# A change to a kernel

A Trainium2 kernel in raw Bass. Each change is traced through the code before it is run; then its result is given, and at the end why.

## The inputs

The reference program's inputs, by name, type and shape:

~~~text
L0_attn_x: float32 [8, 256, 128]
L0_attn_Wq: float32 [128, 128]
L0_attn_bq: float32 [128]
L0_attn_Wk: float32 [128, 128]
L0_attn_bk: float32 [128]
L0_attn_Wv: float32 [128, 128]
L0_attn_bv: float32 [128]
L0_attn_Wo: float32 [128, 128]
L0_attn_bo: float32 [128]
L0_ffn_router_w: float32 [8, 128]
L0_ffn_router_bias: float32 [8]
L0_ffn_sw1: float32 [128, 256]
L0_ffn_sw3: float32 [128, 256]
L0_ffn_sw2: float32 [256, 128]
L0_ffn_ew1: float32 [8, 128, 128]
L0_ffn_ew2: float32 [8, 128, 128]
~~~

## The kernel

This version passes the check below. Parts that the changes do not touch are left out, as marked.

~~~python
from contextlib import ExitStack
import numpy as np
import concourse.bass as bass
from concourse import mybir
F32 = mybir.dt.float32
F32R = mybir.dt.float32r
ALU = mybir.AluOpType
ACT = mybir.ActivationFunctionType
AX = mybir.AxisListType
P = 128
NB, S = 8, 256
H, HD = 16, 8
TOK = NB * S
NTILE = TOK // P
GT = 512
NG = TOK // GT
TPG = GT // P
QT = S // P
NAB, NPAIR = 2, 8
HPS = 4
SPB = H // HPS
NSTEP = NB * SPB
NRING = 2
NMAX = 3
LEAD = 6
NSLOT = 4
NE = 8
PIECES = 16
NSH = 2
NHB = 3
VW = HD + 1
ROW0 = HD * NAB
ZERO_ROW = 96
SCALE = float(np.float32(1.0) / np.sqrt(np.float32(HD)))
EPS = 1e-5
SPLIT = 512 + NE * P + 256
W1, W3, E1, W2, E2, RW = 0, 256, 512, 512 + NE * P, 512 + NE * P + 256, 512 + 2 * NE * P + 256
WCOLS = RW + NE
def build_layer(nc, x, w_attn, b_rows, w_ffn, out):
    ctx = ExitStack()
    with ctx:
        def sb(name, shape, dt=F32):
            return ctx.enter_context(nc.sbuf_tensor(name, shape, dt))
        def sem(name):
            return ctx.enter_context(nc.semaphore(name))
        gate_dram = nc.dram_tensor("gate_scratch", (NE, TOK), F32, kind="Internal").ap()
        wa_all = sb("wa", [P, 4 * P + 3])
        wa = wa_all[:, 0:4 * P].rearrange("p (w d) -> p w d", w=4)
        bqkv = wa_all[:, 4 * P:]
        brow = sb("brow", [P, P + NE])
        bo_all = sb("bo_all", [P, P])
        wf = sb("wf", [P, RW])
        rw = sb("rw", [P, NE])
        wf_hi = sb("wf_hi", [P, RW], F32R)
        rw_parts = sb("rw_parts", [P, 2, NE], F32R)
        ident = sb("ident", [P, P])
        earlier = sb("earlier", [P, NE, NE])
        minus_half = sb("minus_half", [P, TPG])
        zero_col = sb("zero_col", [P, 1])
        one_rows = sb("one_rows", [2, 1, S], F32R)
        xs = sb("xs", [P, NTILE, P])
# ... lines 62 to 67 left out
        qstack = sb("qstack", [P, NSLOT, NPAIR, S], F32R)
        kstack = sb("kstack", [P, NSLOT, NAB, NPAIR, S], F32R)
# ... lines 70 to 93 left out
        picked = sb("picked", [P, TPG, NE])
        den = sb("den", [P, TPG])
        den_ok = sb("den_ok", [P, TPG])
        den_inv = sb("den_inv", [P, TPG])
        equal_share = sb("equal_share", [P, TPG])
        comb = sb("comb", [P, TPG, NE])
        comb_t = sb("comb_t", [NE, 2, S])
        sh_hi = kstack[:, 0, :, :, :].rearrange("p a r q -> p (a r q)").rearrange("p (j t) -> p j t", j=NSH)
        sh_lo = kstack[:, 1, :, :, :].rearrange("p a r q -> p (a r q)").rearrange("p (j t) -> p j t", j=NSH)
        gates = [kstack[:, 2 + i, :, :, :].rearrange("p a r q -> p (a r q)").rearrange("p (e t) -> p e t", e=NE).bitcast(F32)
                 for i in range(2)]
        ffn = probs_mem[:, :].rearrange("p (n t) -> p n t", n=8)
        act_out, hid, acc_t = ffn[:, 0:2, :], ffn[:, 2:2 + NHB, :], ffn[:, 5, :]
        res2 = ffn[:, 6, :].rearrange("p (t d) -> p t d", t=TPG)
        stats2 = ffn[:, 7, 0:6 * TPG].rearrange("p (t n) -> p t n", t=TPG)
        mv2 = ffn[:, 7, 64:64 + 2 * TPG].rearrange("p (t n) -> p t n", t=TPG)
        rstd2 = ffn[:, 7, 128:128 + TPG]
        ring = [ctx.enter_context(nc.psum_tensor(f"ring{i}", [P, 512], F32)) for i in range(NRING)]
        max_bank = [ctx.enter_context(nc.psum_tensor(f"max_bank{i}", [P, 512], F32)) for i in range(NMAX)]
        pv_bank = ctx.enter_context(nc.psum_tensor("pv_bank", [P, 512], F32))
        misc_bank = [ctx.enter_context(nc.psum_tensor(f"misc_bank{i}", [P, 512], F32)) for i in range(2)]
        pro_bank = ring + misc_bank
        shared_bank = [max_bank[0:2], ring[0:2]]
# ... lines 117 to 120 left out
        ident_set, rows_set, zero_set, earlier_set = sem("ident_set"), sem("rows_set"), sem("zero_set"), sem("earlier_set")
# ... lines 122 to 126 left out
        first_q_loaded = sem("first_q_loaded")
        ones_loaded = [sem(f"ones_loaded{i}") for i in range(NSLOT)]
        stack_loaded = [sem(f"stack_loaded{i}") for i in range(NSLOT)]
        shift_loaded = [sem(f"shift_loaded{i}") for i in range(2)]
        max_scores, max_taken, top_split = sem("max_scores"), sem("max_taken"), sem("top_split")
        scores_made, probs_made, pv_made, pv_taken = sem("scores_made"), sem("probs_made"), sem("pv_made"), sem("pv_taken")
        misc_made, misc_act, misc_dve = sem("misc_made"), sem("misc_act"), sem("misc_dve")
        dve_chain, pool_chain = sem("dve_chain"), sem("pool_chain")
        xb_made, stats_made, rstd_made, y_made, yt_hi_made = (
            sem("xb_made"), sem("stats_made"), sem("rstd_made"), sem("y_made"), sem("yt_hi_made"))
        route_dve, route_pool = sem("route_dve"), sem("route_pool")
        gate_stored, gates_loaded = (
            [sem(f"{n}{i}") for i in range(2)] for n in ("gate_stored", "gates_loaded"))
        rw_split, w_hi_made, w_split = sem("rw_split"), sem("w_hi_made"), sem("w_split")
        up_made, act_made, hid_made, hi_made, down_made = (
            sem("up_made"), sem("act_made"), sem("hid_made"), sem("hi_made"), sem("down_made"))
        lo_made = [sem("lo_made_even"), sem("lo_made_odd")]
        acc_taken, fin_made, fin_stats, fin_rstd, fin_out = (
            sem("acc_taken"), sem("fin_made"), sem("fin_stats"), sem("fin_rstd"), sem("fin_out"))
        out_stored = sem("out_stored")
        UP0 = NSTEP
        EX0 = UP0 + NG * NSH
        NEX = NG * NE
        NHID = NG * NSH + NEX
        LAG = 2
        LAST = EX0 + NEX + LAG + 9
        HALVES = [(t, half) for t in range(-LEAD, LAST) for half in range(2)]
        jobs = {h: [] for h in HALVES}
        PRO = [(k, g) for g in range(NG) for k in ("xT", "k", "q", "v")] + [("bo", 0)]
# ... lines 156 to 158 left out
        PRE = 10
        for n in range(PRE, len(PRO)):
            jobs[(n - PRE + 1) // 2 - LEAD, (n - PRE + 1) % 2].append(("project", n))
        for b in range(NB):
            jobs[SPB * b - 2, 0].append(("shift", b))
            first = SPB * (b + 1)
            when = {"norm": 2, "attT": 3, "wo": 4, "y": 5, "yT": 7}
            if b == NB - 1:
                when = {"norm": 1, "attT": 3, "wo": 5, "y": 9, "yT": 11}
            for kind, half_tick in when.items():
                jobs[first + half_tick // 2, half_tick % 2].append((kind, b))
            late = b // 2 == NG - 1
            router = 2 * EX0 if late else 2 * first + (9 if b < 2 else 8)
            jobs[router // 2, router % 2].append(("router", b))
            if b % 2:
                for kind, n in (("route0", 1), ("sig", 2), ("route1", 3), ("route2", 4), ("route3", 6),
                                ("rank", 8), ("route4", 9), ("den", 10), ("route5", 11)):
                    n = router + n * (2 if late else 1)
                    jobs[n // 2, n % 2].append((kind, b // 2))
                comb_tick = {NG - 1: EX0 + 16, NG - 2: EX0 + 1}.get(b // 2, router // 2 + 7)
                for i in range(2):
                    jobs[comb_tick, i].append(("combT", b - 1 + i))
        for g in range(NG):
            jobs[max(UP0 + 1, EX0 + NE * (g - 1)), 1].append(("load gates", g))
        for n in range(NG * NSH):
            jobs[UP0 + n, 1].append(("hidden", n))
        for m in range(NEX):
            jobs[EX0 + m, 0].append(("hidden", NG * NSH + m))
            jobs[EX0 + m + LAG, 1].append(("down", m))
            if m % NE == NE - 1:
                g = m // NE
                for kind, i in (("accT", 0), ("finT", 1), ("rstd2", 2), ("norm2", 7)):
                    jobs[EX0 + m + LAG + 1 + i, 0].append((kind, g))
        def step(t):
            return 0 <= t < NSTEP
        PRO_TAKER = {(k, g): "dve" if k == "bo" or k in ("q", "k") and g < 2 else "act" for k, g in PRO}
        PRO_READ = {"act": pro_act, "dve": pro_dve}
        pro_taken = {u: sum(PRO_TAKER[w] == PRO_TAKER[u] for w in PRO[:n + 1]) for n, u in enumerate(PRO)}
        hi_order = [u for u in PRO if u[0] in ("q", "k")]
        def wait_pro(eng, u):
            eng.wait_ge(PRO_READ[PRO_TAKER[u]], pro_taken[u])
        def wait_hi(eng, u):
            eng.wait_ge(qk_hi_made, hi_order.index(u) + 1)
        TAKER = {"shift": "act", "norm": "dve",
                 "attT": "act", "wo": "dve", "yT": "dve", "router": "act", "combT": "act"}
        MISC_READ = {"act": misc_act, "dve": misc_dve}
# ... lines 205 to 207 left out
        def heads_of(i):
            n, k = divmod(i % SPB, 2)
            return [(n, 2 * j + k) for j in range(HPS)]
        def misc_of(u):
            return misc_bank[made[u] % 2]
        def wait_taken(eng, u):
            eng.wait_ge(MISC_READ[TAKER[u[0]]], taken[u])
        def wait_parts(eng, i, g, lo):
            u = ("qk"[i], g)
            if not lo:
                wait_hi(eng, u)
            elif g < 2:
                wait_pro(eng, u)
            else:
                eng.wait_ge(qk_lo_made, hi_order.index(u) - 3)
        def wait_stack(eng, b):
            s = b % NSLOT
            eng.wait_ge(stack_loaded[s], 16 * (9 * (b // NSLOT + 1) + 2 * (b // NSLOT) - (3 if s == 0 else 0)))
            if b == 0:
                eng.wait_ge(first_q_loaded, 16 * 3)
        def link(eng, chain, count, ins):
            count[0] += 1
            ins.then_inc(chain, 1)
            eng.wait_ge(chain, count[0])
        def hidden_parts(n):
            g, j = divmod(n, NSH)
            return sh_hi[:, j, tokens(g)], sh_lo[:, j, tokens(g)]
        def lo_by_dve(n):
            return n % 2 == 0 or n == NG * NSH - 1
        def tokens(g):
            return slice(g * GT, (g + 1) * GT)
        def tiles(g):
            return slice(g * TPG, (g + 1) * TPG)
        def stack_q(eng, b):
            g, t0 = b // 2, b % 2 * S
            eng.wait_ge(q_cleared[b % NSLOT], 1)
            for i, part in enumerate((0, 0, 1)):
                wait_parts(eng, 0, g, part)
                r = 32 * i + ROW0
                eng.dma_start(qstack[r:r + NAB * HD, b % NSLOT, :, :].bitcast(F32),
                              parts[g][:, 0, part, t0:t0 + S].bitcast(F32)).then_inc(
                                  stack_loaded[b % NSLOT] if b else first_q_loaded, 16)
        block = ctx.enter_context(nc.Block())
        @block.sync
        def _(sp):
            xg = x.rearrange("b (t p) d -> p (b t) d", p=P)
            outg = out.rearrange("b (t p) d -> p (b t) d", p=P)
            sp.dma_start(xs[:, tiles(0), :], xg[:, tiles(0), :]).then_inc(x_loaded[0], 16)
            for g in range(1, NG):
                sp.dma_start(xs[:, tiles(g), :], xg[:, tiles(g), :]).then_inc(x_loaded[g], 16)
            sp.dma_start(brow[:, :], b_rows.to_broadcast([P, P + NE])).then_inc(brow_loaded, 16)
            def move(dst, src):
                return sp.dma_start(dst.bitcast(F32), src.bitcast(F32))
            def ones(b):
                sp.wait_ge(rows_set, 1)
                sp.wait_ge(k_cleared[b], 1)
                for ab in range(NAB):
                    move(kstack[32 * ab:32 * ab + 2, b, ab, :, :],
                         one_rows[:, :, :].to_broadcast([2, NPAIR, S])).then_inc(ones_loaded[b], 16)
            def stack(b):
                s, g, t0 = b % NSLOT, b // 2, (b % 2) * S
                if b < NSLOT:
                    ones(b)
                else:
                    sp.wait_ge(scores_made, 4 * SPB * (b - NSLOT + 1))
                    for r in (0, 32):
                        move(qstack[r:r + 2, s, :, :], kstack[ZERO_ROW:ZERO_ROW + 2, s, 0, :, :]).then_inc(stack_loaded[s], 16)
                for i, part in ((0, 0), (2, 0), (1, 1)):
                    wait_parts(sp, 1, g, part)
                    for ab in range(NAB):
                        r = 32 * i + ROW0 + HD * ab
                        move(kstack[r:r + HD, s, ab, :, :],
                             parts[g][64 * ab:64 * ab + 64, 1, part, t0:t0 + S]).then_inc(stack_loaded[s], 16)
                if b:
                    stack_q(sp, b)
            def load_gates(g):
                if g < 2:
                    sp.wait_ge(scores_made, 4 * NSTEP)
                else:
                    sp.wait_ge(hid_made, NG * NSH + NE * (g - 1))
                for i in range(2):
                    sp.wait_ge(gate_stored[i], 16 * (g + 1))
                src = gate_dram.rearrange("(o e) t -> o e t", o=1)[:, :, tokens(g)]
                sp.dma_start(gates[g % 2], src.to_broadcast([P, NE, GT])).then_inc(gates_loaded[g % 2], 16)
            for b in range(3):
                stack(b)
            for tick, half in HALVES:
                for kind, b in jobs[tick, half]:
                    if kind == "shift":
                        wait_taken(sp, (kind, b))
                        for ab in range(NAB):
                            move(qstack[32 * ab:32 * ab + 2, b % NSLOT, :, :],
                                 top_rows[16 * ab:16 * ab + 16, b % 2, :]).then_inc(shift_loaded[b % 2], 16)
                        if b == 0:
                            stack(3)
                    if kind == "combT":
                        wait_taken(sp, (kind, b))
                        sp.dma_start(gate_dram[:, b * S:(b + 1) * S], comb_t[:, b % 2, :]).then_inc(gate_stored[b % 2], 16)
                    if kind == "norm2":
                        sp.wait_ge(fin_out, b + 1)
                        sp.dma_start(outg[:, tiles(b), :], xs[:, tiles(b), :]).then_inc(out_stored, 16)
                    if kind == "load gates":
                        load_gates(b)
                if half and step(tick) and tick % SPB == 3 and tick // SPB + NSLOT < NB:
                    stack(tick // SPB + NSLOT)
                    if tick // SPB + NSLOT == NB - 1:
                        for b in (NB - 2, NB - 1):
                            wait_stack(sp, b)
                        sp.dma_start(wf[:, :], w_ffn[:, 0:RW]).then_inc(wf_loaded, 16)
            sp.wait_ge(out_stored, 16 * NG)
        @block.gpsimd
        def _(pool):
            cnt = [0]
            def chain(ins):
                link(pool, pool_chain, cnt, ins)
            chain(pool.memset(ident[:, :], 0.0))
            pool.affine_select(out=ident[:, :], in_=ident[:, :], compare_op=ALU.not_equal, fill=1.0, base=0,
                               pattern=[[-1, P]], channel_multiplier=1).then_inc(ident_set, 1)
            pool.memset(one_rows[:, :, :].bitcast(F32), 1.0).then_inc(rows_set, 1)
            def clear(s):
                pool.memset(kstack[:, s, :, :, :].bitcast(F32), 0.0).then_inc(k_cleared[s], 1)
                pool.memset(qstack[:, s, :, :].bitcast(F32), 0.0).then_inc(q_cleared[s], 1)
            clear(2)
            stack_q(pool, 0)
# ... lines 332 to 348 left out
            for g in range(NG):
                pool.tensor_tensor(xs[:, tiles(g), :], xs[:, tiles(g), :],
                                   bo_all[:, None, :].to_broadcast([P, TPG, P]), ALU.add).then_inc(xb_made, 1)
            cuts = [slice(c, c + SPLIT // PIECES) for c in range(0, SPLIT, SPLIT // PIECES)]
            assert cuts[-1].stop == SPLIT
            for tick, half in HALVES:
                piece = 2 * (tick - SPB * (NSLOT + 1)) + half
                if 0 <= piece < PIECES:
# ... lines 357 to 360 left out
                    c = cuts[piece]
                    pool.tensor_scalar(wf_hi[:, c], wf[:, c], 1.0, None, ALU.mult).then_inc(w_hi_made, 1)
                    pool.wait_ge(w_hi_made, piece + 1)
                    pool.tensor_tensor(wf_lo[:, c], wf[:, c], wf_hi[:, c].bitcast(F32), ALU.subtract).then_inc(w_split, 1)
                for kind, n in jobs[tick, half]:
                    if kind == "wo":
                        pool.wait_ge(stats_made, n + 1)
                        chain(pool.tensor_scalar(rstd1[:, :], mv1[:, :, 1], EPS, None, ALU.add))
                        pool.tensor_tensor(rstd1[:, :], rstd1[:, :], minus_half[:, 0:QT], ALU.pow).then_inc(rstd_made, 1)
                    if kind == "rstd2":
                        pool.wait_ge(fin_stats, n + 1)
                        chain(pool.tensor_scalar(rstd2, mv2[:, :, 1], EPS, None, ALU.add))
                        pool.tensor_tensor(rstd2, rstd2, minus_half[:, :], ALU.pow).then_inc(fin_rstd, 1)
                    if kind == "route0":
                        wait_taken(pool, ("router", 2 * n + 1))
                        pool.tensor_scalar(expl[:, :, :], expl[:, :, :], 1.0, None, ALU.add).then_inc(route_pool, 1)
                    if kind == "route1":
                        pool.wait_ge(route_dve, 3 * n + 1)
                        chain(pool.tensor_tensor(sel[:, :, :], sig[:, :, :],
                                                 brow[:, None, P:].to_broadcast([P, TPG, NE]), ALU.add))
                        for t in range(TPG):
                            ins = pool.tensor_tensor(diff[:, t, :, :], sel[:, t, None, :].to_broadcast([P, NE, NE]),
                                                     sel[:, t, :, None].to_broadcast([P, NE, NE]), ALU.subtract)
                        chain(ins)
                    if kind == "route2":
# ... lines 386 to 389 left out
                    if kind == "route3":
# ... lines 391 to 393 left out
                        pool.tensor_tensor(diff[:, :, :, :], diff[:, :, :, :], tie[:, :, :, :],
                                           ALU.add).then_inc(route_pool, 1)
                    if kind == "route4":
                        pool.wait_ge(route_dve, 3 * n + 2)
                        chain(pool.tensor_scalar(mask[:, :, :], rank[:, :, :], 1.5, None, ALU.is_lt))
                        pool.tensor_tensor(picked[:, :, :], mask[:, :, :], sig[:, :, :], ALU.mult).then_inc(route_pool, 1)
                    if kind == "route5":
# ... lines 401 to 408 left out
                        if n:
                            pool.wait_ge(misc_made, made["combT", 2 * n - 1])
                        pool.tensor_tensor(comb[:, :, :], picked[:, :, :], mask[:, :, :], ALU.add).then_inc(route_pool, 1)
                    if kind == "hidden" and n < NG * NSH and not lo_by_dve(n):
                        pool.wait_ge(hi_made, n + 1)
# ... lines 414 to 416 left out
        def _(act):
            act.dma_start(wa_all[:, :], w_attn).then_inc(wa_loaded, 16)
            act.dma_start(rw[:, :], w_ffn[:, RW:]).then_inc(rw_loaded, 16)
            def take_projection(n):
                kind, g = PRO[n]
                bank = pro_bank[n % len(pro_bank)]
                if kind == "bo":
                    return
                act.wait_ge(pro_made, n + 1)
                if kind == "xT":
                    nc.scalar.copy(xt[:, g, :], bank[:, :]).then_inc(pro_act, 1)
                elif kind == "v":
                    nc.scalar.copy(v_parts[:, g * TPG * H // 2:(g + 1) * TPG * H // 2, 0:3:2, 0:HD],
                                   bank[:, :].rearrange("p (n k d) -> p n k d", k=2, d=HD)).then_inc(pro_act, 1)
                else:
                    i = "qk".index(kind)
                    if n == 1:
                        act.wait_ge(wa_loaded, 16)
                    nc.scalar.activation(parts[g][:, i, 0, :], bank[:, :], ACT.Identity,
                                         bias=bqkv[:, i:i + 1]).then_inc(qk_hi_made, 1)
# ... lines 437 to 439 left out
            def hi_part(n):
                act.wait_ge(hid_made, n + 1)
                nc.scalar.copy(hidden_parts(n)[0], hid[:, n % NHB, :]).then_inc(hi_made, 1)
            for n in range(PRE):
                take_projection(n)
            for tick, half in HALVES:
                for c in (2 * half, 2 * half + 1):
                    if step(tick):
                        k = 4 * tick + c
                        act.wait_ge(scores_made, k + 1)
                        if tick >= 2:
                            act.wait_ge(pv_made, tick - 1)
                        if k == 4:
                            act.wait_ge(qk_lo_made, 4)
                        nc.scalar.activation(probs[:, k // 2 % 4, c % 2 * 512:(c % 2 + 1) * 512], ring[k % NRING][:, :],
                                             ACT.Exp, scale=SCALE).then_inc(probs_made, 1)
                    if c == 2 and step(tick - 1) and tick % 2 == 0:
                        i = tick - 1
                        act.wait_ge(pv_made, i + 1)
                        nc.scalar.copy(att_raw[:, i // SPB % 2, i % SPB // 2, :], pv_bank[:, 0:S]).then_inc(pv_taken, 1)
                for kind, b in jobs[tick, half]:
                    if TAKER.get(kind) == "act" or kind == "yT":
                        act.wait_ge(misc_made, made[kind, b])
                    if kind == "project":
                        take_projection(b)
                    if kind in TAKER:
                        misc = misc_of((kind, b))
                    if kind == "shift":
                        if b >= 2:
                            act.wait_ge(shift_loaded[b % 2], 32 * (b // 2))
                        nc.scalar.copy(top_rows[:, b % 2, :], misc[0:NAB * 2 * NPAIR, 0:S]).then_inc(misc_act, 1)
                    if kind == "attT":
                        nc.scalar.copy(att_t[:, :], misc[:, 0:S]).then_inc(misc_act, 1)
                    if kind == "yT":
                        nc.scalar.copy(yt_hi[:, b * S:(b + 1) * S], misc[:, 0:S]).then_inc(yt_hi_made, 1)
                    if kind == "router":
                        if b % 2 == 0 and b:
                            act.wait_ge(route_dve, 3 * (b // 2) - 2)
                        nc.scalar.activation(expl[:, QT * (b % 2):QT * (b % 2) + QT, :],
                                             misc[:, 0:QT * NE].rearrange("p (t e) -> p t e", e=NE), ACT.Exp,
                                             scale=-1.0).then_inc(misc_act, 1)
                    if kind == "combT":
                        if b >= 2:
                            act.wait_ge(gate_stored[b % 2], 16 * (b // 2))
                        nc.scalar.copy(comb_t[:, b % 2, :], misc[0:NE, 0:S]).then_inc(misc_act, 1)
                    if kind == "hidden":
                        act.wait_ge(up_made, b + 1)
                        if b >= 2:
                            act.wait_ge(hid_made, b - 1)
                        if b < NG * NSH:
                            nc.scalar.activation(act_out[:, b % 2, :], shared_bank[b % 2][0][:, :], ACT.Silu).then_inc(act_made, 1)
                        else:
                            nc.scalar.activation(act_out[:, b % 2, :], expert_bank[(b - NG * NSH) % 3][:, :], ACT.Gelu).then_inc(act_made, 1)
                        if 0 < b <= NG * NSH:
                            hi_part(b - 1)
                    if kind == "accT":
                        act.wait_ge(down_made, NE * (b + 1))
                        if b:
                            act.wait_ge(fin_made, b)
                        nc.scalar.copy(acc_t, max_bank[b % 2][:, :]).then_inc(acc_taken, 1)
        @block.vector
        def _(dve):
            cnt = [0]
            def chain(ins):
                link(dve, dve_chain, cnt, ins)
            dve.memset(zero_col[:, :], 0.0).then_inc(zero_set, 1)
            dve.wait_ge(zero_set, 1)
            def clear(tile, n, cleared):
                dve.tensor_copy(tile, zero_col[:, :].to_broadcast([P, n])).then_inc(cleared, 1)
            def take_projection(n):
                kind, g = PRO[n]
# ... lines 511 to 517 left out
                if kind == "bo":
                    dve.wait_ge(brow_loaded, 16)
                    dve.wait_ge(pro_made, n + 1)
                    dve.tensor_tensor(bo_all[:, :], bank[:, 0:P], brow[:, 0:P], ALU.add).then_inc(pro_dve, 1)
            for s in range(2):
                clear(kstack[:, s, :, :, :].rearrange("p a r q -> p (a r q)"), NAB * NPAIR * S, k_cleared[s])
                clear(qstack[:, s, :, :].rearrange("p r q -> p (r q)"), NPAIR * S, q_cleared[s])
            dve.memset(pv_bank[:, :], 0.0).then_inc(pv_cleared, 1)
            def lo_part(n):
                dve.wait_ge(hi_made, n + 1)
                hi, lo = hidden_parts(n)
                dve.tensor_tensor(lo, hid[:, n % NHB, :], hi.bitcast(F32), ALU.subtract).then_inc(lo_made[n % 2], 1)
# ... lines 530 to 532 left out
            for tick, half in HALVES:
                if step(tick + LEAD):
# ... lines 535 to 538 left out
                    for c in range(2):
# ... lines 540 to 542 left out
                        dve.tensor_reduce(top[:, half, h:h + 3:2], max_bank[n % NMAX][:, :].rearrange("p (h k) -> p h k", h=2),
                                          AX.X, ALU.max).then_inc(max_taken, 1)
                    if half and i % SPB == SPB - 1:
                        dve.wait_ge(max_taken, 4 * (i + 1))
# ... lines 547 to 553 left out
                for kind, b in jobs[tick, half]:
# ... lines 555 to 566 left out
                    if kind == "wo":
# ... lines 568 to 571 left out
                        dve.tensor_tensor(res1[:, :, :], misc[:, 0:S].rearrange("p (t d) -> p t d", t=QT),
                                          xs[:, QT * b:QT * b + QT, :], ALU.add).then_inc(misc_dve, 1)
                        wait_taken(dve, (kind, b))
                        for t in range(QT):
# ... lines 576 to 593 left out
                    if kind == "rank":
                        dve.wait_ge(route_pool, 4 * b + 2)
                        dve.tensor_reduce(rank[:, :, :], diff[:, :, :, :], AX.X, ALU.add).then_inc(route_dve, 1)
                    if kind == "den":
                        dve.wait_ge(route_pool, 4 * b + 3)
# ... lines 599 to 601 left out
                    if kind == "hidden":
                        dve.wait_ge(act_made, b + 1)
                        n = b - NHB
                        if 0 <= n < NG * NSH:
                            dve.wait_ge(lo_made[n % 2], n // 2 + 1)
                        m = b - NG * NSH
                        if m >= NHB:
                            dve.wait_ge(down_made, m - NHB + 1)
                        if m >= 0:
                            dve.wait_ge(gates_loaded[m // NE % 2], 16 * (m // NE // 2 + 1))
                        other = shared_bank[b % 2][1][:, :] if m < 0 else gates[m // NE % 2][:, m % NE, :]
                        dve.tensor_tensor(hid[:, b % NHB, :], act_out[:, b % 2, :], other, ALU.mult).then_inc(hid_made, 1)
                        if 0 < b <= NG * NSH and lo_by_dve(b - 1):
                            lo_part(b - 1)
                    if kind == "finT":
                        dve.wait_ge(fin_made, b + 1)
                        if b:
                            dve.wait_ge(fin_out, b)
                        chain(dve.tensor_tensor(res2, pv_bank[:, :].rearrange("p (t d) -> p t d", t=TPG),
                                                xs[:, tiles(b), :], ALU.add))
                        for t in range(TPG):
                            ins = dve.bn_stats(stats2[:, t, :], res2[:, t, :])
                        chain(ins)
                        for t in range(TPG):
                            ins = dve.bn_aggr(mv2[:, t, :], stats2[:, t, :])
                        ins.then_inc(fin_stats, 1)
                    if kind == "norm2":
                        dve.wait_ge(fin_rstd, b + 1)
                        for t in range(TPG):
                            ins = dve.tensor_scalar(xs[:, b * TPG + t, :], res2[:, t, :], mv2[:, t, 0:1],
                                                    rstd2[:, t:t + 1], ALU.subtract, ALU.mult)
                        ins.then_inc(fin_out, 1)
        @block.tensor
        def _(pe):
            mm = nc.tensor.matmul
            def project(n):
                kind, g = PRO[n]
                bank = pro_bank[n % len(pro_bank)]
                if n >= len(pro_bank):
                    wait_pro(pe, PRO[n - len(pro_bank)])
                if kind == "xT":
                    pe.wait_ge(x_loaded[g], 16)
# ... lines 644 to 655 left out
                ins.then_inc(pro_made, 1)
            def three(out_ap, w_hi, w_lo, m_hi, m_lo, first, last):
                mm(out_ap, w_lo, m_hi, start=first, stop=False)
                mm(out_ap, w_hi, m_lo, start=False, stop=False)
                return mm(out_ap, w_hi, m_hi, start=False, stop=last)
# ... lines 661 to 674 left out
            def scores(i, c):
                b, heads = i // SPB, heads_of(i)
                s, k, kt = b % NSLOT, 4 * i + c, c // 2
                if i % SPB == 0 and c == 0:
                    pe.wait_ge(shift_loaded[b % 2], 32 * (b // 2 + 1))
                if k >= NRING:
                    pe.wait_ge(probs_made, k - NRING + 1)
                for j in range(2):
                    ab, r = heads[2 * (c % 2) + j]
                    ins = mm(ring[k % NRING][:, j * S:(j + 1) * S], kstack[:, s, ab, r, kt * P:(kt + 1) * P],
                             qstack[:, s, r, :], start=True, stop=True)
                ins.then_inc(scores_made, 1)
            def times_v(i, kt):
                b, (n, k) = i // SPB, divmod(i % SPB, 2)
# ... lines 689 to 704 left out
            for tick, half in HALVES:
# ... lines 706 to 712 left out
                for kind, b in jobs[tick, half]:
# ... lines 714 to 765 left out
                    if kind == "hidden" and b < NG * NSH:
                        g, j = divmod(b, NSH)
                        if b == 0:
                            pe.wait_ge(max_taken, 4 * NSTEP)
                            pe.wait_ge(w_split, PIECES)
                        elif b == 1:
                            pe.wait_ge(probs_made, 4 * NSTEP)
                        else:
                            pe.wait_ge(hid_made, b - 1)
                        wait_taken(pe, ("yT", 2 * g + 1))
                        for n, w in enumerate((W1, W3)):
# ... lines 777 to 780 left out
                    if kind == "hidden" and b >= NG * NSH:
                        m = b - NG * NSH
                        g, e = divmod(m, NE)
                        if m in (1, 2):
                            pe.wait_ge(hid_made, NG * NSH)
                        if m >= 3:
                            pe.wait_ge(act_made, b - 2)
# ... lines 788 to 790 left out
                    if kind == "down":
                        g, e = divmod(b, NE)
                        acc = max_bank[g % 2][:, :]
                        if e == 0:
                            pe.wait_ge(hid_made, NG * NSH - 1)
                            if g >= 2:
                                pe.wait_ge(acc_taken, g - 1)
                            for j in range(NSH):
                                pe.wait_ge(lo_made[j], g + 1)
                                c = slice(W2 + j * P, W2 + (j + 1) * P)
                                three(acc, wf_hi[:, c], wf_lo[:, c], sh_hi[:, j, tokens(g)], sh_lo[:, j, tokens(g)],
                                      j == 0, False)
                        n = NG * NSH + b
                        pe.wait_ge(hid_made, n + 1)
                        mm(acc, wf[:, E2 + e * P:E2 + (e + 1) * P], hid[:, n % NHB, :], start=False,
                           stop=e == NE - 1).then_inc(down_made, 1)
                    if kind == "finT":
                        pe.wait_ge(acc_taken, b + 1)
                        if b:
                            pe.wait_ge(fin_stats, b)
                        for t in range(TPG):
                            ins = nc.tensor.transpose(pv_bank[:, t * P:(t + 1) * P], acc_t[:, t * P:(t + 1) * P], ident[:, :])
                        ins.then_inc(fin_made, 1)
_ARGS = ("x", "w_attn", "b_rows", "w_ffn")
def lay_out(i):
    def by_ab_d_pair(w):
        return w.reshape(-1, NAB, NPAIR, HD).transpose(0, 1, 3, 2).reshape(w.shape)
    wq, wk = (by_ab_d_pair(np.asarray(i[f"L0_attn_W{n}"])) for n in "qk")
    biases = [by_ab_d_pair(np.asarray(i[f"L0_attn_b{n}"])[None]).T for n in "qk"] + [np.asarray(i["L0_attn_bv"])[:, None]]
    w_attn = np.concatenate([wq, wk, np.asarray(i["L0_attn_Wv"]), np.asarray(i["L0_attn_Wo"])] + biases, axis=1)
    b_rows = np.concatenate([np.asarray(i["L0_attn_bo"]), np.asarray(i["L0_ffn_router_bias"])])[None]
    rows = lambda w: np.asarray(w).transpose(1, 0, 2).reshape(P, -1)
    w_ffn = np.concatenate([np.asarray(i["L0_ffn_sw1"]), np.asarray(i["L0_ffn_sw3"]), rows(i["L0_ffn_ew1"]),
                            rows(np.asarray(i["L0_ffn_sw2"]).reshape(NSH, P, P)), rows(i["L0_ffn_ew2"]),
                            np.asarray(i["L0_ffn_router_w"]).T], axis=1)
    return dict(zip(_ARGS, (np.asarray(i["L0_attn_x"]), w_attn, b_rows, w_ffn)))
def kernel(**inputs):
    import concourse.bacc as _bacc
    from concourse.bass_utils import run_bass_kernel_spmd as _run
    nc = _bacc.Bacc("TRN2", target_bir_lowering=False, num_devices=1)
    arrays = {f"{n}_dram": np.ascontiguousarray(a) for n, a in lay_out(inputs).items()}
    args = [nc.dram_tensor(n, a.shape, mybir.dt.from_np(a.dtype), kind="ExternalInput").ap() for n, a in arrays.items()]
    args.append(nc.dram_tensor("out_dram", (NB, S, P), F32, kind="ExternalOutput").ap())
    build_layer(nc, *args)
    return _run(nc, [arrays], core_ids=[0]).results[0]["out_dram"]
~~~

## The check

Each version is built for the chip and then run in the instruction-level simulator with its race detector on. The run must end, and the outputs must be finite and agree with the reference within bounds. A version can fail by a data race, a semaphore race, a deadlock, NaN or inf, wrong values, a read of memory that it has not written, or a refusal by the build. The simulator fills memory that was never written with NaN and refuses most reads of bytes that still belong to an earlier tile. The race detector takes semaphore waits and drains, with what follows from them, as order. Queue order serves between TensorE's matmuls and transposes, except in the row-tile case below; on another engine it does not order a compute instruction's write after an earlier compute instruction's read, whatever the distance. It also counts as data races, when nothing orders them, two engines on one PSUM bank and 32-partition quadrant, reads included; two matmuls from different row tiles of one tiling mode into one bank and quadrant; and two Pool instructions in which different Q7 cores both read or both write the same 16 partitions, the cores being counted from each operand's start partition. A wait on an engine's compute instruction covers its earlier compute instructions. Most reads of SBUF or PSUM bytes last written under another tensor's name are refused, padding included.

## Change 1, to the kernel above

~~~diff
--- before.py
+++ after.py
@@ -43,7 +43,7 @@
             return ctx.enter_context(nc.sbuf_tensor(name, shape, dt))
         def sem(name):
             return ctx.enter_context(nc.semaphore(name))
-        gate_dram = nc.dram_tensor("gate_scratch", (NE, TOK), F32, kind="Internal").ap()
+        gate_dram = nc.dram_tensor("gate_scratch", (NG, NE, GT), F32, kind="Internal").ap()
         wa_all = sb("wa", [P, 4 * P + 3])
         wa = wa_all[:, 0:4 * P].rearrange("p (w d) -> p w d", w=4)
         bqkv = wa_all[:, 4 * P:]
@@ -100,8 +100,8 @@
         comb_t = sb("comb_t", [NE, 2, S])
         sh_hi = kstack[:, 0, :, :, :].rearrange("p a r q -> p (a r q)").rearrange("p (j t) -> p j t", j=NSH)
         sh_lo = kstack[:, 1, :, :, :].rearrange("p a r q -> p (a r q)").rearrange("p (j t) -> p j t", j=NSH)
-        gates = [kstack[:, 2 + i, :, :, :].rearrange("p a r q -> p (a r q)").rearrange("p (e t) -> p e t", e=NE).bitcast(F32)
-                 for i in range(2)]
+        gates = [kstack[:, 2 + i, :, :, :].rearrange("p a r q -> p (a r q)").bitcast(F32) for i in range(2)]
+        gates += [qstack[:, 2 * i:2 * i + 2, :, :].rearrange("p s r q -> p (s r q)").bitcast(F32) for i in range(2)]
         ffn = probs_mem[:, :].rearrange("p (n t) -> p n t", n=8)
         act_out, hid, acc_t = ffn[:, 0:2, :], ffn[:, 2:2 + NHB, :], ffn[:, 5, :]
         res2 = ffn[:, 6, :].rearrange("p (t d) -> p t d", t=TPG)
@@ -135,8 +135,8 @@
         xb_made, stats_made, rstd_made, y_made, yt_hi_made = (
             sem("xb_made"), sem("stats_made"), sem("rstd_made"), sem("y_made"), sem("yt_hi_made"))
         route_dve, route_pool = sem("route_dve"), sem("route_pool")
-        gate_stored, gates_loaded = (
-            [sem(f"{n}{i}") for i in range(2)] for n in ("gate_stored", "gates_loaded"))
+        gate_stored = [sem(f"gate_stored{i}") for i in range(2)]
+        gates_loaded = [sem(f"gates_loaded{g}") for g in range(NG)]
         rw_split, w_hi_made, w_split = sem("rw_split"), sem("w_hi_made"), sem("w_split")
         up_made, act_made, hid_made, hi_made, down_made = (
             sem("up_made"), sem("act_made"), sem("hid_made"), sem("hi_made"), sem("down_made"))
@@ -168,18 +168,19 @@
             for kind, half_tick in when.items():
                 jobs[first + half_tick // 2, half_tick % 2].append((kind, b))
             late = b // 2 == NG - 1
-            router = 2 * EX0 if late else 2 * first + (9 if b < 2 else 8)
+            router = 2 * (UP0 + 6) if late else 2 * first + (9 if b < 2 else 8)
             jobs[router // 2, router % 2].append(("router", b))
             if b % 2:
                 for kind, n in (("route0", 1), ("sig", 2), ("route1", 3), ("route2", 4), ("route3", 6),
                                 ("rank", 8), ("route4", 9), ("den", 10), ("route5", 11)):
-                    n = router + n * (2 if late else 1)
+                    n = router + n
                     jobs[n // 2, n % 2].append((kind, b // 2))
-                comb_tick = {NG - 1: EX0 + 16, NG - 2: EX0 + 1}.get(b // 2, router // 2 + 7)
+                comb_tick = {NG - 1: UP0 + 13, NG - 2: UP0 + 4}.get(b // 2, router // 2 + 7)
                 for i in range(2):
                     jobs[comb_tick, i].append(("combT", b - 1 + i))
+        FIN = [(g, 0, TPG) for g in range(NG - 1)] + [(NG - 1, t, t + TPG // 2) for t in (0, TPG // 2)]
         for g in range(NG):
-            jobs[max(UP0 + 1, EX0 + NE * (g - 1)), 1].append(("load gates", g))
+            jobs[UP0 + (1, 2, 6, 14)[g], 1].append(("load gates", g))
         for n in range(NG * NSH):
             jobs[UP0 + n, 1].append(("hidden", n))
         for m in range(NEX):
@@ -188,7 +189,9 @@
             if m % NE == NE - 1:
                 g = m // NE
                 for kind, i in (("accT", 0), ("finT", 1), ("rstd2", 2), ("norm2", 7)):
-                    jobs[EX0 + m + LAG + 1 + i, 0].append((kind, g))
+                    for f, (group, t0, t1) in enumerate(FIN):
+                        if group == g:
+                            jobs[EX0 + m + LAG + 1 + i, 0].append((kind, f))
         def step(t):
             return 0 <= t < NSTEP
         PRO_TAKER = {(k, g): "dve" if k == "bo" or k in ("q", "k") and g < 2 else "act" for k, g in PRO}
@@ -234,6 +237,8 @@
             return sh_hi[:, j, tokens(g)], sh_lo[:, j, tokens(g)]
         def lo_by_dve(n):
             return n % 2 == 0 or n == NG * NSH - 1
+        def fin_bank(f):
+            return max_bank[NG % 2] if FIN[f][1] else pv_bank
         def tokens(g):
             return slice(g * GT, (g + 1) * GT)
         def tiles(g):
@@ -281,14 +286,11 @@
                 if b:
                     stack_q(sp, b)
             def load_gates(g):
-                if g < 2:
-                    sp.wait_ge(scores_made, 4 * NSTEP)
-                else:
-                    sp.wait_ge(hid_made, NG * NSH + NE * (g - 1))
+                sp.wait_ge(scores_made, 4 * NSTEP)
                 for i in range(2):
                     sp.wait_ge(gate_stored[i], 16 * (g + 1))
-                src = gate_dram.rearrange("(o e) t -> o e t", o=1)[:, :, tokens(g)]
-                sp.dma_start(gates[g % 2], src.to_broadcast([P, NE, GT])).then_inc(gates_loaded[g % 2], 16)
+                src = gate_dram.rearrange("(o g) e t -> o g (e t)", o=1)[:, g, :]
+                sp.dma_start(gates[g], src.to_broadcast([P, NE * GT])).then_inc(gates_loaded[g], 16)
             for b in range(3):
                 stack(b)
             for tick, half in HALVES:
@@ -302,10 +304,12 @@
                             stack(3)
                     if kind == "combT":
                         wait_taken(sp, (kind, b))
-                        sp.dma_start(gate_dram[:, b * S:(b + 1) * S], comb_t[:, b % 2, :]).then_inc(gate_stored[b % 2], 16)
+                        sp.dma_start(gate_dram[b // 2, :, b % 2 * S:(b % 2 + 1) * S], comb_t[:, b % 2, :]).then_inc(gate_stored[b % 2], 16)
                     if kind == "norm2":
                         sp.wait_ge(fin_out, b + 1)
-                        sp.dma_start(outg[:, tiles(b), :], xs[:, tiles(b), :]).then_inc(out_stored, 16)
+                        g, t0, t1 = FIN[b]
+                        t = slice(g * TPG + t0, g * TPG + t1)
+                        sp.dma_start(outg[:, t, :], xs[:, t, :]).then_inc(out_stored, 16)
                     if kind == "load gates":
                         load_gates(b)
                 if half and step(tick) and tick % SPB == 3 and tick // SPB + NSLOT < NB:
@@ -314,7 +318,7 @@
                         for b in (NB - 2, NB - 1):
                             wait_stack(sp, b)
                         sp.dma_start(wf[:, :], w_ffn[:, 0:RW]).then_inc(wf_loaded, 16)
-            sp.wait_ge(out_stored, 16 * NG)
+            sp.wait_ge(out_stored, 16 * len(FIN))
         @block.gpsimd
         def _(pool):
             cnt = [0]
@@ -369,8 +373,9 @@
                         pool.tensor_tensor(rstd1[:, :], rstd1[:, :], minus_half[:, 0:QT], ALU.pow).then_inc(rstd_made, 1)
                     if kind == "rstd2":
                         pool.wait_ge(fin_stats, n + 1)
-                        chain(pool.tensor_scalar(rstd2, mv2[:, :, 1], EPS, None, ALU.add))
-                        pool.tensor_tensor(rstd2, rstd2, minus_half[:, :], ALU.pow).then_inc(fin_rstd, 1)
+                        t = slice(*FIN[n][1:])
+                        chain(pool.tensor_scalar(rstd2[:, t], mv2[:, t, 1], EPS, None, ALU.add))
+                        pool.tensor_tensor(rstd2[:, t], rstd2[:, t], minus_half[:, t], ALU.pow).then_inc(fin_rstd, 1)
                     if kind == "route0":
                         wait_taken(pool, ("router", 2 * n + 1))
                         pool.tensor_scalar(expl[:, :, :], expl[:, :, :], 1.0, None, ALU.add).then_inc(route_pool, 1)
@@ -493,10 +498,13 @@
                         if 0 < b <= NG * NSH:
                             hi_part(b - 1)
                     if kind == "accT":
-                        act.wait_ge(down_made, NE * (b + 1))
-                        if b:
-                            act.wait_ge(fin_made, b)
-                        nc.scalar.copy(acc_t, max_bank[b % 2][:, :]).then_inc(acc_taken, 1)
+                        g, t0, t1 = FIN[b]
+                        if t0 == 0:
+                            act.wait_ge(down_made, NE * (g + 1))
+                            if g:
+                                act.wait_ge(fin_made, g)
+                        c = slice(t0 * P, t1 * P)
+                        nc.scalar.copy(acc_t[:, c], max_bank[g % 2][:, c]).then_inc(acc_taken, 1)
         @block.vector
         def _(dve):
             cnt = [0]
@@ -608,27 +616,29 @@
                         if m >= NHB:
                             dve.wait_ge(down_made, m - NHB + 1)
                         if m >= 0:
-                            dve.wait_ge(gates_loaded[m // NE % 2], 16 * (m // NE // 2 + 1))
-                        other = shared_bank[b % 2][1][:, :] if m < 0 else gates[m // NE % 2][:, m % NE, :]
+                            dve.wait_ge(gates_loaded[m // NE], 16)
+                        other = shared_bank[b % 2][1][:, :] if m < 0 else gates[m // NE][:, m % NE * GT:(m % NE + 1) * GT]
                         dve.tensor_tensor(hid[:, b % NHB, :], act_out[:, b % 2, :], other, ALU.mult).then_inc(hid_made, 1)
                         if 0 < b <= NG * NSH and lo_by_dve(b - 1):
                             lo_part(b - 1)
                     if kind == "finT":
+                        g, t0, t1 = FIN[b]
                         dve.wait_ge(fin_made, b + 1)
-                        if b:
-                            dve.wait_ge(fin_out, b)
-                        chain(dve.tensor_tensor(res2, pv_bank[:, :].rearrange("p (t d) -> p t d", t=TPG),
-                                                xs[:, tiles(b), :], ALU.add))
-                        for t in range(TPG):
+                        if g and t0 == 0:
+                            dve.wait_ge(fin_out, g)
+                        chain(dve.tensor_tensor(res2[:, t0:t1, :], fin_bank(b)[:, t0 * P:t1 * P].rearrange("p (t d) -> p t d", d=P),
+                                                xs[:, g * TPG + t0:g * TPG + t1, :], ALU.add))
+                        for t in range(t0, t1):
                             ins = dve.bn_stats(stats2[:, t, :], res2[:, t, :])
                         chain(ins)
-                        for t in range(TPG):
+                        for t in range(t0, t1):
                             ins = dve.bn_aggr(mv2[:, t, :], stats2[:, t, :])
                         ins.then_inc(fin_stats, 1)
                     if kind == "norm2":
+                        g, t0, t1 = FIN[b]
                         dve.wait_ge(fin_rstd, b + 1)
-                        for t in range(TPG):
-                            ins = dve.tensor_scalar(xs[:, b * TPG + t, :], res2[:, t, :], mv2[:, t, 0:1],
+                        for t in range(t0, t1):
+                            ins = dve.tensor_scalar(xs[:, g * TPG + t, :], res2[:, t, :], mv2[:, t, 0:1],
                                                     rstd2[:, t:t + 1], ALU.subtract, ALU.mult)
                         ins.then_inc(fin_out, 1)
         @block.tensor
@@ -805,11 +815,12 @@
                         mm(acc, wf[:, E2 + e * P:E2 + (e + 1) * P], hid[:, n % NHB, :], start=False,
                            stop=e == NE - 1).then_inc(down_made, 1)
                     if kind == "finT":
+                        g, t0, t1 = FIN[b]
                         pe.wait_ge(acc_taken, b + 1)
-                        if b:
-                            pe.wait_ge(fin_stats, b)
-                        for t in range(TPG):
-                            ins = nc.tensor.transpose(pv_bank[:, t * P:(t + 1) * P], acc_t[:, t * P:(t + 1) * P], ident[:, :])
+                        if g and t0 == 0:
+                            pe.wait_ge(fin_stats, g)
+                        for t in range(t0, t1):
+                            ins = nc.tensor.transpose(fin_bank(b)[:, t * P:(t + 1) * P], acc_t[:, t * P:(t + 1) * P], ident[:, :])
                         ins.then_inc(fin_made, 1)
 _ARGS = ("x", "w_attn", "b_rows", "w_ffn")
 def lay_out(i):
~~~

### Trace

1. Hunks in order.
   - `gate_dram` becomes (4, 8, 512).
   - `gates` becomes four flat views: kstack slots 2 and 3, then qstack slots 0-1 and 2-3.
   - `gates_loaded` becomes one semaphore per group.
   - The last group's router moves from half 80 to half 76, with route steps one half apart. combT of groups 2 and 3 moves to ticks 36 and 45. Gate loads move to ticks 33, 34, 38 and 46.
   - `FIN` splits the last group's finish in two, and `fin_bank` puts the second half in `max_bank[0]`.
   - `load_gates` loses its `hid_made` wait.
   - The gate store, output store, rstd2, accT, finT and norm2 are re-indexed by `FIN`.

2. Constants: UP0 = 32, EX0 = 40, NEX = 32, LAST = 83. FIN = (0,0,4), (1,0,4), (2,0,4), (3,0,2), (3,2,4), so f equals g wherever t0 is 0.

3. Sizes. A kstack slot holds 2·8·256 = 4096 elements. Two qstack slots hold 2·8·256 = 4096, and NE·GT = 4096. The slot slice is contiguous, so `"p s r q -> p (s r q)"` merges. The source `"(o g) e t -> o g (e t)"` gives [1, 4, 4096]; index g leaves [1, 4096], broadcast to 128 rows as `b_rows` is. Both ends are F32. The store `gate_dram[b // 2, :, ...]` is [8, 256], like `comb_t[:, b % 2, :]`. The product reads columns e·512 to e·512+511, the order in which e and t were merged.

4. Can a gate load overwrite live qstack bytes? Loads 2 and 3 each follow `sp.wait_ge(scores_made, 4 * NSTEP)`, that is 128. The last scores matmul carries that count, and it covers all earlier PE reads, the maxima included, since those run six ticks ahead. Shift writes to rows 0-1 and 32-33 precede scores through `pe.wait_ge(shift_loaded[b % 2], 32 * (b // 2 + 1))`. Stack writes reach PE through a wait that lies in the maxima (partly left out); for batches 6 and 7 SP also does `wait_stack`. The tensor name stays qstack. Other views in lines 70 to 93 are unseen.

5. The removed `hid_made` wait protected reuse of two buffers. Now each of the four is loaded once, and DVE waits `gates_loaded[m // NE], 16`: m = 0 group 0, m = 15 group 1, m = 31 group 3. Nothing is reloaded, so the wait has no remaining job.

6. DRAM order. Load g waits for both `gate_stored[i]` at 16(g+1). Could two stores in flight mix their counts? ACT's combT b waits `gate_stored[b % 2], 16 * (b // 2)` before refilling comb_t, and SP stores only after that copy is taken. Stores per semaphore are therefore serial, and full counts mean landed data. SP meets combT 4 and 5 at tick 36 before load 2 at 38.5, and combT 6 and 7 at 45 before load 3 at 46.5. SP cannot wait for its own later store.

7. Moved router chain, group 3, in halves: router 76, route0 77, sig 78, route1 79, route2 80, route3 82, rank 84, route4 85, den 86, route5 87, combT 90 and 91. yT of batch 7 is at half 75, before 76. ACT's router 6 waits `route_dve` at 3·3−2 = 7, which is group 2's sig at half 58. Group 2's route5 is at half 67 and its combT at 72 and 73. Group 3's route5 waits `made["combT", 5]` before overwriting comb at 87. route_pool counts four per group, so the printed waits 4b+2 and 4b+3 also cover the previous group's Pool reads.

8. Misc order near there: wo7 (69), combT4 (72), combT5 (73), yT7 (75), router6, router7 (76), combT6, combT7. Two banks alternate by `made[u] % 2`, and a bank's previous reader always lies in an earlier half: combT5 after wo7, yT7 after combT4, router7 after yT7. Lines 205 to 207 and the PE waits are unseen, but names, not fixed numbers, appear in every printed lookup.

9. Deadlock? One wait points forward: Pool's `hidden` n waits `hi_made, n + 1`, made by ACT in hidden n+1 a tick later.
   - n = 1 at 33.5: `route5` of group 2 precedes it in that half's list. ACT hidden 2 at 34.5 needs nothing from Pool after that.
   - n = 3 at 35.5: ACT must pass combT 4 and combT 5 (36.0, 36.5) to hidden 4. Those need route5 of group 2, already issued at 33.5, and `gate_stored` 32 from stores at tick 27. PE's combT5 needs wo7 taken by DVE at 34.5. Closed without Pool.
   - n = 5 at 37.5: ACT must pass router 6 and 7 at 38.0 to hidden 6 at 38.5. Router needs yT7, DVE's y7 and `rstd_made` from Pool at 34.5, before 37.5. It needs no route0.
   - DVE's sig at 39.0 waits for route0 at 38.5, after n = 5 in Pool's stream. ACT hidden 6 needs `hid_made` 5, from 36.5, and PE needs the same. No cycle.
   - DVE hidden 8 at 40.0 needs lo n = 5, which Pool has issued by then. lo_part(7) waits for ACT's hi_part(7) in the same half, which waits for `hid_made` 8 at 39.5.
   - rank at 42.0 waits for route3 at 41.0, den at 43.0 for route4 at 42.5.

10. Split finish. accT f = 3 at tick 74 waits `down_made` 32 and `fin_made` 3. f = 4 has no wait but follows on ACT's stream, behind those waits. It writes acc_t columns 256 to 511, last read by transposes of f = 2, which `fin_made` 3 covers. PE may read columns 0 to 255 for f = 3 meanwhile; the bytes are disjoint.

11. Banks. f = 3 transposes write `pv_bank` after `fin_stats` 3, by which DVE has read group 2. f = 4 writes `max_bank[NG % 2]`, which is `max_bank[0]`, after `acc_taken` 5. Its last reader was accT f = 2, third on acc_taken, and group 3 accumulates in `max_bank[1]`. The Trainium skill's PSUM page calls two engines on one bank and quadrant a collision, reads included: DVE reading pv_bank beside PE writing max_bank[0], or ACT reading max_bank[1] beside PE on pv_bank, are different banks. DVE reads each only after `fin_made` 4 or 5.

12. SBUF in the finish. DVE f = 3 waits `fin_out` 3, which covers norm2 f = 2 and all reads of res2, stats2 and mv2; f = 4 follows on the same stream with columns 2 and 3. Pool's rstd2 f = 4 waits `fin_stats` 5, after DVE's group 2 read of rstd2, and its two instructions are chained. norm2 f waits `fin_rstd` f+1, so the residual read of xs precedes the overwrite; f = 3 writes tiles 12-13, f = 4 tiles 14-15. The last norm2 is at 40+31+2+1+7 = 81, inside the ticks up to 82. `out_stored` reaches 80, and `16 * len(FIN)` is 80.

13. Earlier users of these counters: down g = 2 and 3 wait `acc_taken` 1 and 2, which f = 0 and 1 give. ACT, PE and DVE waits for g = 1 to 3 use counts g, all reached before f = 3 counts.

14. Weighing: no fault stands. The riskiest new access is the gate DMA into qstack, closed by `sp.wait_ge(scores_made, 4 * NSTEP)`; next is max_bank[0] in finT, closed by `pe.wait_ge(acc_taken, b + 1)`. What remains is unseen lines. The forecast is a pass.

Verdict before the run: it passes the check (chance of passing: 87 in 100).

### Result

The version passed the check. It also gave the right result on a Trainium2 chip.

## Why change 1 passed

A near version failed with a data race:

~~~text
PsumBankConflict: PSUM bank conflict (core 0): DVE READ(pv_bank) and the earlier PE WRITE(pv_bank) both use PSUM bank 5, partitions 0-31, and nothing orders them: the earlier instruction is PE instruction #1185 and engine DVE is only synchronized with PE instructions through #1183.
Prior Instruction I-3807 :  PE Matmult out=[dt.float32@pv_bank_set+384:[[512, 128], [1, 128]]] in=[dt.float32@ident_set:[[128, 128], [1, 128]], dt.float32@probs_mem_set+2944:[[4096, 128], [1, 128]]] start_tensor_calc=True stop_tensor_calc=True is_transpose=True tile_size=(128, 128) tile_position=(0, 0)  update:S[fin_made]++1
[cut]
~~~

From that version to this one:

~~~diff
--- before.py
+++ after.py
@@ -238,4 +238,6 @@
         def lo_by_dve(n):
             return n % 2 == 0 or n == NG * NSH - 1
+        def fin_bank(f):
+            return max_bank[NG % 2] if FIN[f][1] else pv_bank
         def tokens(g):
             return slice(g * GT, (g + 1) * GT)
@@ -625,5 +627,5 @@
                         if g and t0 == 0:
                             dve.wait_ge(fin_out, g)
-                        chain(dve.tensor_tensor(res2[:, t0:t1, :], pv_bank[:, t0 * P:t1 * P].rearrange("p (t d) -> p t d", d=P),
+                        chain(dve.tensor_tensor(res2[:, t0:t1, :], fin_bank(b)[:, t0 * P:t1 * P].rearrange("p (t d) -> p t d", d=P),
                                                 xs[:, g * TPG + t0:g * TPG + t1, :], ALU.add))
                         for t in range(t0, t1):
@@ -819,5 +821,5 @@
                             pe.wait_ge(fin_stats, g)
                         for t in range(t0, t1):
-                            ins = nc.tensor.transpose(pv_bank[:, t * P:(t + 1) * P], acc_t[:, t * P:(t + 1) * P], ident[:, :])
+                            ins = nc.tensor.transpose(fin_bank(b)[:, t * P:(t + 1) * P], acc_t[:, t * P:(t + 1) * P], ident[:, :])
                         ins.then_inc(fin_made, 1)
 _ARGS = ("x", "w_attn", "b_rows", "w_ffn")
~~~

The easiest place to break was the last group's finish. `FIN` splits it into f = 3 (columns 0 to 255) and f = 4 (columns 256 to 511), and PE's wait on `fin_stats` runs only under `if g and t0 == 0`. So PE may transpose f = 4 while DVE still reads the first half for f = 3.

The column ranges are disjoint, but the rule stated by the check and the PSUM page goes by bank and 32-partition quadrant, reads included. What keeps it right is `return max_bank[NG % 2] if FIN[f][1] else pv_bank`: f = 4 goes to `max_bank[0]`, f = 3 stays in `pv_bank`.

The near version wrote both halves to `pv_bank`. Its message names a PE transpose at `pv_bank_set+384`, which is t = 3, and a DVE read of `pv_bank` synchronized only through #1183 while the write is #1185. With two transposes per half, #1183 likely ends f = 3 and the read is likely f = 3's residual add, which waits for `fin_made` 4, not 5.

The new bank is free. Group 3 accumulates in `max_bank[1]`, and `pe.wait_ge(acc_taken, b + 1)` asks for 5, after ACT's group 2 read of `max_bank[0]`, which is the third.

The trace in hindsight. The forecast was right. Step 11 decided it: it set "DVE reading pv_bank beside PE writing max_bank[0]" against the bank rule and found different banks; the near version failed because it put those two accesses in one bank.

Step 1 has three slips. "Gate loads move to ticks 33, 34, 38 and 46": load 0 stays at tick 33, since the old max(33, 32) is 33. "route steps one half apart": route2 is at half 80 and route3 at 82, as step 7 lists. The gate store is not "re-indexed by `FIN`": its line goes by batch, with `gate_dram[b // 2, :, b % 2 * S:(b % 2 + 1) * S]`, as step 3 uses it.

Steps 4 and 8 leaned on left-out lines: the stack wait for PE, the other views, and the `made` and `taken` tables. The pass settles those doubts for the simulator, and the reported chip run gave the right result.

To carry over. When a finish step is split so that one half's PE write can overlap another engine's read of the other half, check that the halves lie in different PSUM banks (or quadrants), since disjoint columns do not separate them.
